# A change to a kernel

A Trainium2 kernel in raw Bass. Each change is traced through the code before it is run; then its result is given, and at the end why.

## The inputs

From the reference program:

~~~python
kernel_name = 'mk_xattn_ffn_d2_seqx_r8_f9e1e2'
~~~

The reference program's inputs, by name, type and shape:

~~~text
x: float32 [8, 128, 256]
ctx_2048: float32 [8, 128, 256]
L0_xattn_theta_w: float32 [64, 128]
L0_xattn_theta_b: float32 [64]
L0_xattn_phi_w: float32 [64, 128]
L0_xattn_phi_b: float32 [64]
L0_xattn_g_w: float32 [64, 128]
L0_xattn_g_b: float32 [64]
L0_xattn_ln_gamma: float32 [64, 256]
L0_xattn_ln_beta: float32 [64, 256]
L0_xattn_out_w: float32 [128, 64]
L0_xattn_out_b: float32 [128]
L0_ffn_w_gate: float32 [1024, 256]
L0_ffn_w_up: float32 [1024, 256]
L0_ffn_w_down: float32 [256, 1024]
L1_xattn_Wq: float32 [256, 256]
L1_xattn_bq: float32 [256]
L1_xattn_Wkv: float32 [256, 512]
L1_xattn_bkv: float32 [512]
L1_xattn_Wp: float32 [256, 256]
L1_xattn_bp: float32 [256]
L1_ffn_w1: float32 [1024, 256]
L1_ffn_b1: float32 [1024]
L1_ffn_gamma: float32 [1024]
L1_ffn_beta: float32 [1024]
L1_ffn_w2: float32 [256, 1024]
L1_ffn_b2: float32 [256]
~~~

## The kernel

This version passes the check below. Parts that the changes do not touch are left out, as marked.

~~~python
from contextlib import ExitStack
import numpy as np
import concourse.bass as bass
from concourse import mybir
ALU = mybir.AluOpType
ACT = mybir.ActivationFunctionType
AX = mybir.AxisListType
F32 = mybir.dt.float32
BF16 = mybir.dt.bfloat16
I16 = mybir.dt.int16
P = 128
T = 8
NP = T // 2
D = 256
F = 1024
FC = F // P
L = 64
H = 16
HD = D // H
NK = T * P
SLOT = 64
EPS = 1e-5
QMIN = 1e-8
LN255 = float(np.log(255.0))
TINY = 2.0 ** -100
U = T * H
RND_LAG = 2
MOVE_LAG = 3
DVE_MOVE_LAG = 4
TR_LAG = 5
AV_LAG = 7
O_LAG = 6
PROJ_LAG = 9
TOKEN_BANKS = (0, 1, 6, 7)
MOVE_EVERY = 5
GATE_BANKS = (4, 5, 0, 1)
UP_BANKS = (6, 7, 2, 3)
ROWS = ["bq", "bk", "bp", "b2"]
WIDE_ROWS = ["b1", "gamma", "beta"]
def projected_at(u):
    t, r = divmod(u - PROJ_LAG, H)
    return t - 1 if r == 0 and 1 <= t < T else None
def by_dve(u):
    return u % MOVE_EVERY == 0
def moved_by_dve(u):
    return u // MOVE_EVERY + 1
def build(nc, x, ctx_in, att_w, out_w, gam_bet, cols, ident, hada, blk, rows, wide_rows, w_gate, w_up, w_down,
          wq, wkv, wp, w1, w2, out):
    with ExitStack() as stack:
        def sb(name, shape, dt=F32):
            return stack.enter_context(nc.sbuf_tensor(name, shape, dt))
        def sem(name):
            return stack.enter_context(nc.semaphore(name))
        xs = sb("xs", [P, T, D])
        cx = sb("cx", [P, T, D])
        xc = sb("xc", [P, T, D])
        x1 = sb("x1", [P, T, D])
        xn = sb("xn", [P, T, D])
        x2, x3 = xc, xs
        attw = sb("attw", [P, 3 * L])
        outw = sb("outw", [P, P])
        gb = sb("gb", [P, 2, D])
        col = sb("col", [P, 6])
        idf = sb("idf", [P, P])
        idb = sb("idb", [P, P], BF16)
        h128 = sb("h128", [P, P])
        half_mean = sb("half_mean", [P, P])
        ones = sb("ones", [P, P])
        mhalf = sb("mhalf", [P, T])
        row = sb("row", [P, len(ROWS) * D])
        rowv = {n: row[:, D * i:D * i + D] for i, n in enumerate(ROWS)}
        wqs = sb("wqs", [P, 2, D])
        wkvs = sb("wkvs", [P, 2, 2 * D])
        wps = sb("wps", [P, 2, D])
        stage = sb("stage", [P, 2, 2 * F])
        tern = sb("tern", [P, 5, 2 * F], BF16)
        wint = sb("wint", [P, 2 * F], I16)
        wsum = sb("wsum", [P, 5])
        wmean = sb("wmean", [P, 5])
        wrec = sb("wrec", [P, 5])
        st = sb("st", [P, T, 2, 6])
        mv = sb("mv", [P, 4, T, 2])
        ve = sb("ve", [P, 4, T])
        rstd = sb("rstd", [P, 4, T])
        small = sb("small", [P, 24, T])
        am, amr, sd, fac, ymx, ycl, yrc, yqs, ydq, nmr = (small[:, i, :] for i in range(10))
        fsum, fneg, fsq, fvar, frs, fnrs = (small[:, i, :] for i in range(10, 16))
        ra = sb("ra", [P, 9 * 1024])
        thph = ra[:, 0:2048].rearrange("p (j n) -> p j n", j=NP)
        gsb = ra[:, 2048:2560].rearrange("p (b n) -> p b n", b=2)
        prob = ra[:, 2560:4608].rearrange("p (b n) -> p b n", b=2)
        probT = ra[:, 4608:6656].rearrange("p (b n) -> p b n", b=2)
        tx = ra[:, 6656:7168].rearrange("p (b n) -> p b n", b=2)
        hh = ra[:, 7168:7680].rearrange("p (b n) -> p b n", b=2)
        hh2 = ra[:, 7680:8192].rearrange("p (b n) -> p b n", b=2)
        kT = ra[:, 0:4096].bitcast(BF16).rearrange("p (j n) -> p j n", j=H // 2)
        qT = ra[:, 4096:8192].bitcast(BF16).rearrange("p (t j n) -> p t j n", t=T, j=H // 2)
        vq = ra[:, 8192:9216].bitcast(BF16).rearrange("p (t n) -> p t n", t=T)
        rb = sb("rb", [P, 12 * 1024])
        ctxT = rb[:, 0:2048].rearrange("p (c n) -> p c n", c=2)
        vT = rb[:, 2048:4096].rearrange("p (c n) -> p c n", c=2)
        vi = rb[:, 4096:5120].bitcast(I16).rearrange("p (c n) -> p c n", c=2)
        vb = rb[:, 5120:6144].bitcast(BF16).rearrange("p (c n) -> p c n", c=2)
        kb = rb[:, 6144:6656]
        ki = rb[:, 6656:6912].bitcast(I16)
        kh = rb[:, 7168:7680]
        kr1 = rb[:, 7680:8192]
        k3 = [rb[:, 8192 + 1024 * b:9216 + 1024 * b].bitcast(BF16) for b in range(2)]
# ... lines 109 to 148 left out
        def bank(b, n=1):
            return ps[:, b * 512:(b + n) * 512]
        def bank16(b):
            return bank(b).bitcast(BF16)
# ... lines 153 to 165 left out
        w_abs, w_tot, w_scale, w_int, w_tern = (sem(n) for n in ("w_abs", "w_tot", "w_scale", "w_int", "w_tern"))
# ... lines 167 to 175 left out
        xq_done, xq_tr, xq_tr_sb = sem("xq_done"), sem("xq_tr"), sem("xq_tr_sb")
# ... lines 177 to 179 left out
        y_ps, y_scale, y_int, y_bf, y_tr, y_tr_sb, dn_ps, x2_done = (
            sem(n) for n in ("y_ps", "y_scale", "y_int", "y_bf", "y_tr", "y_tr_sb", "dn_ps", "x2_done"))
        q_pad = [sem(f"q_pad{b}") for b in range(2)]
        qz_zero = sem("qz_zero")
        n_tr, n_tr_sb, q_ps, q_four, q_tr, q_tr_sb = (
            sem(n) for n in ("n_tr", "n_tr_sb", "q_ps", "q_four", "q_tr", "q_tr_sb"))
        q_quant = sem("q_quant")
        s_ps, s_max, s_bias, s_exp, s_round, s_tr, s_tr_dve, s_tr_act, s_av = (
            sem(n) for n in ("s_ps", "s_max", "s_bias", "s_exp", "s_round", "s_tr", "s_tr_dve", "s_tr_act", "s_av"))
        o_norm, o_tr, o_tr_sb, p_ps, x3_done, x2b = (
            sem(n) for n in ("o_norm", "o_tr", "o_tr_sb", "p_ps", "x3_done", "x2b"))
        f_ps, f_h, f_gelu, f_mean, f_sq, f_rstd, f_norm, f_gamma, f_scale, f_int, f_bf, f_tr, f_tr_sb, f_dn, f_out, x3b = (
            sem(n) for n in ("f_ps", "f_h", "f_gelu", "f_mean", "f_sq", "f_rstd", "f_norm", "f_gamma", "f_scale",
                             "f_int", "f_bf", "f_tr", "f_tr_sb", "f_dn", "f_out", "x3b"))
        wp_set = sem("wp_set")
# ... lines 195 to 198 left out
        GATE, UP, DOWN, W1, W2 = range(5)
# ... lines 200 to 212 left out
        def _(sp):
# ... lines 214 to 225 left out
            sp.wait_ge(q_four, NP)
            sp.dma_start(wide, wide_rows.to_broadcast([P, wide.shape[1]])).then_inc(ld_wide, 16)
            sp.wait_ge(qz_zero, 1)
            for t in range(T):
                sp.wait_ge(q_tr_sb, t + 1)
# ... lines 231 to 233 left out
                    r = slice(SLOT * e, SLOT * e + SLOT)
                    sp.dma_start(qz[t % 2][r, :, e, :], qT[r, t, :, :]).then_inc(q_pad[t % 2], 16)
            for t in range(T):
                sp.wait_ge(f_out, t + 1)
                sp.dma_start(o_d[:, t, :], xn[:, t, :]).then_inc(out_done, 16)
            sp.wait_ge(out_done, 16 * T)
        @block.gpsimd
        def _(pool):
            link_n = [0]
            def link(ins):
                link_n[0] += 1
                ins.then_inc(pool_link, 1)
                pool.wait_ge(pool_link, link_n[0])
            def rsqrt(src, tmp, dst, n, done):
                link(nc.gpsimd.tensor_scalar(tmp, src, EPS, 1.0, ALU.add, ALU.mult))
                nc.gpsimd.tensor_tensor(dst, tmp, mhalf[:, 0:n], ALU.pow).then_inc(done, 1)
            def ln(stage_i, j):
                pool.wait_ge(ln_stats, NP * stage_i + j + 1)
                rsqrt(mv[:, stage_i, 2 * j:2 * j + 2, 1], ve[:, stage_i, 2 * j:2 * j + 2],
                      rstd[:, stage_i, 2 * j:2 * j + 2], 2, ln_rstd)
            nc.gpsimd.memset(mhalf[:, :], -0.5)
            nc.gpsimd.memset(ones[:, :], 1.0).then_inc(const_set, 1)
            pool.wait_ge(const_set, 1)
            pool.dma_start(row[:, :], rows.to_broadcast([P, row.shape[1]])).then_inc(ld_row, 16)
            for j in range(NP):
                ln(0, j)
            for j in range(NP):
                pool.wait_ge(ld_x[j], 16)
                pool.wait_ge(ld_c[j], 16)
                nc.gpsimd.tensor_tensor(pair(xc, j), pair(xs, j), pair(cx, j), ALU.add).then_inc(xc_set, 1)
            for j in range(NP):
                pool.wait_ge(a_var, j + 1)
                rsqrt(mst[:, j % 2, 1:2], mst[:, j % 2, 2:3], mst[:, j % 2, 3:4], 1, a_rstd)
            for b in range(2):
                v = k3[b].rearrange("p (a s d) -> p a s d", s=4, d=HD)
                nc.gpsimd.memset(v[:, :, 3, :], 0.0).then_inc(k_zero, 1)
            for j in range(NP):
                v = k3[j % 2].rearrange("p (a s d) -> p a s d", s=4, d=HD)
                pool.wait_ge(k_hi, j + 1)
                h3 = kh.rearrange("p (a d) -> p a d", d=HD)
                r3 = kr1.rearrange("p (a d) -> p a d", d=HD)
                link(nc.gpsimd.tensor_tensor(r3, h3, v[:, :, 0, :], ALU.subtract))
                link(nc.gpsimd.tensor_copy(v[:, :, 1, :], r3))
                nc.gpsimd.tensor_tensor(v[:, :, 2, :], r3, v[:, :, 1, :], ALU.subtract).then_inc(k_three, 1)
            for j in range(NP):
                ln(1, j)
            for hf in range(2):
                for level in range(3):
                    n = 3 * hf + level
                    if level == 0:
                        pool.wait_ge(gu_out, FC * (hf + 1))
                    if n >= 1:
                        pool.wait_ge(mix_sum, n)
                        pool.wait_ge(mix_dif, n)
                    src, dst = mixing(hf, level)
                    nc.gpsimd.tensor_tensor(dst[:, :, 1], src[:, :, 0], src[:, :, 1], ALU.subtract).then_inc(mix_dif, 1)
            for j in range(NP):
                ln(2, j)
            for j in range(NP):
                pool.wait_ge(x2_done, 2 * j + 2)
                pool.wait_ge(ld_row, 16)
                nc.gpsimd.tensor_tensor(pair(x1, j), pair(x2, j),
                                        rowv["bp"].unsqueeze(1).to_broadcast([P, 2, D]), ALU.add).then_inc(x2b, 1)
            pool.wait_ge(q_ps, NP)
            nc.gpsimd.memset(rb[:, 0:2048], 0.0).then_inc(qz_zero, 1)
            def x3_b2(t):
                pool.wait_ge(x3_done, t + 1)
                nc.gpsimd.tensor_tensor(x1[:, t, :], x3[:, t, :], rowv["b2"], ALU.add).then_inc(x3b, 1)
            for u in range(U):
                t, h = divmod(u, H)
# ... lines 304 to 311 stand in the diff
            def f_minus_mean(t):
                pool.wait_ge(f_gelu, t + 1)
                nc.gpsimd.tensor_scalar(fneg[:, t:t + 1], fsum[:, t:t + 1], -1.0 / F, None, ALU.mult).then_inc(f_mean, 1)
            def f_gammas(t):
                pool.wait_ge(f_norm, t + 1)
                pool.wait_ge(ld_wide, 16)
                nc.gpsimd.tensor_tensor(hw[t], hw[t], rowv["gamma"], ALU.mult).then_inc(f_gamma, 1)
            def f_rstds(t):
                pool.wait_ge(f_sq, t + 1)
                c = slice(t, t + 1)
                link(nc.gpsimd.tensor_scalar(fvar[:, c], fsq[:, c], 1.0 / F, EPS, ALU.mult, ALU.add))
                link(nc.gpsimd.tensor_tensor(frs[:, c], fvar[:, c], mhalf[:, 0:1], ALU.pow))
                nc.gpsimd.tensor_tensor(fnrs[:, c], frs[:, c], fneg[:, c], ALU.mult).then_inc(f_rstd, 1)
            for t in range(T + 1):
                if t < T:
                    f_minus_mean(t)
                if t == 0:
                    ln(3, NP - 1)
                    x3_b2(T - 1)
                if t >= 1:
                    f_gammas(t - 1)
                if t < T:
                    f_rstds(t)
        @block.scalar
        def _(act):
            A = nc.scalar.activation
            act.dma_start(idf[:, :], ident).then_inc(ld_const, 16)
            act.dma_start(col[:, :], cols).then_inc(ld_const, 16)
            act.dma_start(gb[:, :, :], gam_bet).then_inc(ld_const, 16)
            act.dma_start(outw[:, :], out_w).then_inc(ld_const, 16)
            act.dma_start(half_mean[:, :], blk).then_inc(ld_const, 16)
            act.dma_start(h128[:, :], hada).then_inc(ld_const, 16)
            act.wait_ge(ld_const, 96)
            nc.scalar.activation(idb[:, :], idf[:, :], ACT.Copy).then_inc(idb_set, 1)
            def thph_out(j):
                act.wait_ge(a_thph, j + 1)
                b = bank(4 + j % 2)
                A(thph[:, j, 0:D], b[:, 0:D], ACT.Identity, bias=col[:, 0:1])
                A(thph[:, j, D:2 * D], b[:, D:2 * D], ACT.Identity, bias=col[:, 1:2]).then_inc(a_thph_sb, 1)
            def exps(j):
                act.wait_ge(a_max, j + 1)
                if j >= 2:
                    act.wait_ge(a_pT, j - 1)
                for i in range(4):
                    ins = A(prob[:, j % 2, D * i:D * i + D], bank(2 * (j % 2), 2)[:, D * i:D * i + D], ACT.Exp,
                            bias=nmax[:, j % 2, i:i + 1], accum_out=psm[:, j % 2, i:i + 1])
                ins.then_inc(a_exp, 1)
            def pT_out(j):
                act.wait_ge(a_pT, j + 1)
                if j >= 2:
                    act.wait_ge(a_tx, j - 1)
                A(probT[:, j % 2, 0:512], bank(2 * (j % 2)), ACT.Copy).then_inc(a_pT_act, 1)
            def tx_out(j):
                act.wait_ge(a_tx, j + 1)
                if j >= 2:
                    act.wait_ge(a_h, j - 1)
                A(tx[:, j % 2, :], bank(7)[:, D * (j % 2):D * (j % 2) + D], ACT.Identity,
                  bias=col[:, 2:3]).then_inc(a_tx_sb, 1)
            def w_sums(i):
                act.wait_ge(ld_w[i], 16)
                A(tern[:, i, :], wslot(i), ACT.Abs, accum_out=wsum[:, i:i + 1]).then_inc(w_abs, 1)
            def w_round(i):
                act.wait_ge(w_scale, i + 1)
                if i >= 1:
                    act.wait_ge(w_tern, i)
                A(wint[:, :], wslot(i), ACT.Identity, scale=wrec[:, i:i + 1]).then_inc(w_int, 1)
            for j in range(2):
                thph_out(j)
            exps(0)
            exps(1)
# ... lines 382 to 404 left out
            def kT_out(t):
# ... lines 406 to 408 left out
                A(kT[:, :, P * t:P * t + P], bank16(4 + t % 2).rearrange("p (j n) -> p j n", j=H // 2),
# ... lines 410 to 452 left out
            def qT_out(t):
                act.wait_ge(q_tr, t + 1)
                A(qT[:, t, :, :], bank16(4 + t % 2).rearrange("p (j n) -> p j n", j=H // 2),
                  ACT.Copy).then_inc(q_tr_sb, 1)
# ... lines 457 to 463 left out
            def o_out(t):
# ... lines 465 to 467 left out
                A(oT[:, t % 2, :, :], bank(7 if t == T - 1 else 6)[:, 0:D].rearrange("p (c n) -> p c n", c=2),
                  ACT.Copy).then_inc(o_tr_sb, 1)
            for u in range(U + MOVE_LAG):
                if u < U:
# ... lines 472 to 477 left out
                    A(esc[u % 3], bank(2 * (u % 3), 2), ACT.Exp, bias=eb[:, u % 3:u % 3 + 1], scale=sq[:, t, h:h + 1],
                      accum_out=es[:, t % 2, h:h + 1]).then_inc(s_exp, 1)
                w = u - MOVE_LAG
                if 0 <= w < U and not by_dve(w):
# ... lines 482 to 485 left out
                tp = projected_at(w + TR_LAG)
                if tp is not None:
# ... lines 488 to 499 left out
            def f_round(t):
                act.wait_ge(f_scale, t + 1)
                if t >= 2:
                    act.wait_ge(f_bf, t - 1)
# ... lines 504 to 516 left out
        def _(dve):
# ... lines 518 to 652 left out
            def v_out(c):
                dve.wait_ge(v_tr, c + 1)
                V.tensor_copy(vq[:, :, P * c:P * c + P],
                              bank16(6 + c).rearrange("p (t n) -> p t n", t=T)).then_inc(v_tr_sb, 1)
# ... lines 657 to 666 left out
            def w_clip(i):
                dve.wait_ge(w_int, i + 1)
                V.tensor_scalar(tern[:, i, :], wint[:, :], 1.0, -1.0, ALU.min, ALU.max).then_inc(w_tern, 1)
# ... lines 670 to 688 left out
            def xqT_out(j, n, b):
                dve.wait_ge(xq_tr, n + 1)
                V.tensor_copy(xqT[:, :, D * j:D * j + D], b.rearrange("p (c n) -> p c n", c=2)).then_inc(xq_tr_sb, 1)
# ... lines 692 to 704 left out
            for j in range(NP):
# ... lines 706 to 708 left out
                if j >= 1:
                    xqT_out(j - 1, j - 1, bank16((j - 1) % 2)[:, 0:512])
            xqT_out(NP - 1, NP - 1, bank16((NP - 1) % 2)[:, 0:512])
# ... lines 712 to 752 left out
            def y_to_bf(t):
                dve.wait_ge(y_int, t + 1)
                if t >= 2:
                    dve.wait_ge(y_tr, t - 1)
                V.tensor_scalar(yb[:, t % 2, :], yi[:, t % 2, :], 127.0, None, ALU.min).then_inc(y_bf, 1)
            def yT_out(t):
                dve.wait_ge(y_tr, t + 1)
                if t >= 2:
                    dve.wait_ge(dn_ps, t - 1)
                V.tensor_copy(yT[:, t % 2, :], bank16(4 + t % 2)).then_inc(y_tr_sb, 1)
            def y_residual(t):
                dve.wait_ge(dn_ps, t + 1)
                V.scalar_tensor_tensor(out=x2[:, t, :], in0=bank(6 + t % 2)[:, 0:D], scalar=ydq[:, t:t + 1],
                                       in1=x1[:, t, :], op0=ALU.mult, op1=ALU.add).then_inc(x2_done, 1)
            for t in range(T + 2):
                if 1 <= t <= T:
                    y_to_bf(t - 1)
                if t < T:
                    y_scales(t)
                if t == 1 or t == 4:
                    w_scales(3 if t == 1 else 4)
                if 1 <= t <= T:
                    yT_out(t - 1)
                if t >= 2:
                    y_residual(t - 2)
                if t == 2 or t == 5:
                    w_clip(3 if t == 2 else 4)
            def q_quant4(j):
                dve.wait_ge(q_ps, j + 1)
                link(quantise_rows(bank(2 + j % 2).rearrange("p (b n) -> p b n", b=2), rowv["bq"], j, 0.25,
                                   sq[:, 2 * j:2 * j + 2, :].rearrange("p t h -> p (t h)"), ki))
                if j >= 2:
                    dve.wait_ge(q_tr, 2 * (j - 1))
                v = k3[j % 2].rearrange("p (a s d) -> p a s d", s=4, d=HD)
                kq = ki.rearrange("p (a d) -> p a d", d=HD)
                for s in range(4):
                    ins = V.tensor_scalar(v[:, :, s, :], kq, 127.0, -127.0, ALU.min, ALU.max)
                ins.then_inc(q_four, 1)
            for j in range(NP):
                dve.wait_ge(x2_done, 2 * j + 2)
                ln_statistics(2, j, x2)
            for j in range(NP):
                ln_apply(2, j, x2)
            for j in range(NP):
                q_quant4(j)
            dve.wait_ge(ld_qpw, 32)
            for k in range(2):
                ins = V.tensor_scalar(wps[:, k, :], wps[:, k, :], va[:, 1, k:k + 1], None, ALU.mult)
            ins.then_inc(wp_set, 1)
            def o_scale(t):
                dve.wait_ge(s_av, H * t + H)
                if t >= 1:
                    dve.wait_ge(o_norm, t)
                link(V.reciprocal(er[:, :], es[:, t % 2, :]))
                V.tensor_tensor(osb[:, t, :].rearrange("p (h d) -> p h d", h=H),
                                bank(7)[:, 0:D].rearrange("p (h d) -> p h d", h=H),
                                er[:, :].unsqueeze(2).to_broadcast([P, H, HD]), ALU.mult).then_inc(o_norm, 1)
            def o_residual(t):
                dve.wait_ge(p_ps, t + 1)
                dve.wait_ge(x2b, t // 2 + 1)
                V.tensor_tensor(x3[:, t, :], bank(7 if t == T - 1 else 6)[:, 0:D], x1[:, t, :],
                                ALU.add).then_inc(x3_done, 1)
            def f_tokens(j):
                quantise_tokens(j, 127.0, NP + j)
                tj = slice(2 * j, 2 * j + 2)
                link(V.tensor_scalar(sd[:, tj], am[:, tj], wmean[:, W1:W1 + 1], 1.0 / 127.0, ALU.mult, ALU.mult))
            for u in range(U + DVE_MOVE_LAG):
                if u < U:
                    dve.wait_ge(s_ps, u + 1)
                    if u >= 3:
# ... lines 823 to 828 stand in the diff
                    if w >= 3:
                        dve.wait_ge(s_av, w - 2)
                    V.tensor_copy(rT[w % 3], bank16(6)).then_inc(s_tr_dve, 1)
                w = u - RND_LAG
                if 0 <= w < U:
                    dve.wait_ge(s_exp, w + 1)
                    if w >= 3:
                        dve.wait_ge(s_tr, w - 2)
# ... lines 837 to 856 stand in the diff
                dve.wait_ge(f_ps, t + 1)
                V.scalar_tensor_tensor(out=hw[t], in0=bank(2 + 2 * (t % 2), 2), scalar=sd[:, t:t + 1],
                                       in1=rowv["b1"], op0=ALU.mult, op1=ALU.add).then_inc(f_h, 1)
            def f_scales(t):
                dve.wait_ge(f_gamma, t + 1)
                link(V.tensor_tensor(hw[t], hw[t], rowv["beta"], ALU.add))
                c = slice(t, t + 1)
                link(V.tensor_reduce(ymx[:, c], hw[t], AX.X, ALU.max, apply_absolute_value=True))
                link(V.tensor_scalar(ycl[:, c], ymx[:, c], EPS, None, ALU.max))
                link(V.reciprocal(nmr[:, c], ycl[:, c]))
                V.tensor_scalar(fac[:, c], ycl[:, c], wmean[:, W2:W2 + 1], 1.0 / 127.0, ALU.mult, ALU.mult)
                V.tensor_scalar(yrc[:, c], nmr[:, c], 127.0, None, ALU.mult).then_inc(f_scale, 1)
            def f_to_bf(t):
                dve.wait_ge(f_int, t + 1)
                if t >= 2:
                    dve.wait_ge(f_tr, t - 1)
                V.tensor_scalar(yb[:, t % 2, :], yi[:, t % 2, :], 127.0, None, ALU.min).then_inc(f_bf, 1)
            def fT_out(t):
                dve.wait_ge(f_tr, t + 1)
                if t >= 2:
                    dve.wait_ge(f_dn, t - 1)
                V.tensor_copy(yT[:, t % 2, :], bank16(t % 2)).then_inc(f_tr_sb, 1)
            def f_residual(t):
                dve.wait_ge(f_dn, t + 1)
                dve.wait_ge(x3b, t + 1)
                V.scalar_tensor_tensor(out=xn[:, t, :], in0=bank(6 + t % 2)[:, 0:D],
                                       scalar=fac[:, t:t + 1], in1=x1[:, t, :], op0=ALU.mult,
                                       op1=ALU.add).then_inc(f_out, 1)
            for t in range(T + 5):
# ... lines 886 to 891 stand in the diff
                if t == 1:
                    ln_apply(3, NP - 1, x3)
                    f_tokens(NP - 1)
                if t == 3:
                    xqT_out(NP - 1, 2 * NP - 1, bank16(TOKEN_BANKS[NP - 1])[:, 0:512])
                if 2 <= t < T + 2:
                    f_scales(t - 2)
                if 3 <= t < T + 3:
                    f_to_bf(t - 3)
                if 4 <= t < T + 4:
                    fT_out(t - 4)
                if t >= 5:
                    f_residual(t - 5)
        @block.tensor
        def _(pe):
            M = nc.tensor.matmul
            TR = nc.tensor.transpose
            def project(j):
                if j == 0:
                    pe.wait_ge(ld_att, 16)
                pe.wait_ge(ld_c[j], 16)
                pe.wait_ge(ln_out, j + 1)
                if j >= 2:
                    pe.wait_ge(a_thph_sb, j - 1)
                b = bank(4 + j % 2)
                for i in range(2):
                    M(b[L * i:L * i + L, 0:D], attw[:, 0:L], cx[:, 2 * j + i, :], start=True, stop=True)
                for i in range(2):
                    ins = M(b[L * i:L * i + L, D:2 * D], attw[:, L:2 * L], xn[:, 2 * j + i, :], start=True, stop=True)
                ins.then_inc(a_thph, 1)
            def values1(j):
                if j >= 1:
                    pe.wait_ge(a_g_sb, j)
                g = bank(6)[:, D * (j % 2):D * (j % 2) + D]
                for i in range(2):
                    for s in range(2):
                        o = (2 * i + s) * L
                        ins = M(g[:, o:o + L], xn[:, 2 * j + i, P * s:P * s + P], attw[:, 2 * L:3 * L],
                                start=True, stop=True)
                ins.then_inc(a_g, 1)
            def scores1(j):
                pe.wait_ge(a_thph_sb, j + 1)
                if j >= 2:
                    pe.wait_ge(a_pT_act, j - 1)
                    pe.wait_ge(a_pT_dve, j - 1)
                b = bank(2 * (j % 2), 2)
                for i in range(2):
                    r = slice(L * i, L * i + L)
                    for s in range(2):
                        o = (2 * i + s) * D
                        ins = M(b[:, o:o + D], thph[r, j, P * s:P * s + P], thph[r, j, D:2 * D], start=True, stop=True)
                ins.then_inc(a_sc, 1)
            def prob_transposes(j):
                pe.wait_ge(ld_const, 96)
                pe.wait_ge(a_norm, j + 1)
                b = bank(2 * (j % 2), 2)
                for i in range(2):
                    for s in range(2):
                        for c in range(2):
                            o = (2 * i + s) * D + P * c
                            ins = TR(b[:, o:o + P], prob[:, j % 2, (2 * i + c) * D + P * s:(2 * i + c) * D + P * s + P],
                                     idf[:, :])
                ins.then_inc(a_pT, 1)
            def attend1(j):
                pe.wait_ge(a_pT_act, j + 1)
                pe.wait_ge(a_pT_dve, j + 1)
                pe.wait_ge(a_g_sb, j + 1)
                if j >= 1:
                    pe.wait_ge(a_tx_sb, j)
                b = bank(7)[:, D * (j % 2):D * (j % 2) + D]
# ... lines 962 to 1030 left out
            def v_transposes(c):
                pe.wait_ge(v_q, c + 1)
                pe.wait_ge(v_sb, 2)
                for t in range(T):
                    ins = TR(bank16(6 + c)[:, P * t:P * t + P], vb[:, c, P * t:P * t + P], idb[:, :])
# ... lines 1036 to 1045 left out
            def head_transposes(t, src, ready, freed, freed_at, done):
# ... lines 1047 to 1050 left out
                for jj in range(H // 2):
                    o = (t % 2) * 1024 + jj * P
                    ins = TR(bank16(4 + t % 2)[:, jj * P:jj * P + P], src[:, o:o + P], idb[:, :])
# ... lines 1054 to 1077 left out
            def token_transposes(j, n, b):
                pe.wait_ge(xq_done, n + 1)
                if 2 <= n < NP:
                    pe.wait_ge(xq_tr_sb, n - 1)
                for c in range(2):
                    for i in range(2):
                        ins = TR(b[:, D * c + P * i:D * c + P * i + P], tokens(n)[:, D * i + P * c:D * i + P * c + P],
                                 idb[:, :])
                ins.then_inc(xq_tr, 1)
# ... lines 1087 to 1093 left out
            def gate_up(n):
                hf, c = divmod(n, FC)
                if c == 0:
                    pe.wait_ge(xq_tr_sb, 2 * hf + 2)
                if n == 2:
                    pe.wait_ge(sb_done, NP)
                    pe.wait_ge(xq_tr_sb, NP)
# ... lines 1101 to 1118 left out
            def wide_transposes(t, ready, freed, b, done):
                pe.wait_ge(ready, t + 1)
                if t >= 2:
                    pe.wait_ge(freed, t - 1)
                for c in range(FC):
                    ins = TR(b[:, P * c:P * c + P], yb[:, t % 2, P * c:P * c + P], idb[:, :])
                ins.then_inc(done, 1)
            def down(t, w, ready, freed, b, done):
                pe.wait_ge(ready, t + 1)
                if t >= 2:
                    pe.wait_ge(freed, t - 1)
                for c in range(FC):
                    ins = M(b, yT[:, t % 2, P * c:P * c + P], tern[:, w, D * c:D * c + D], start=(c == 0),
                            stop=(c == FC - 1))
                ins.then_inc(done, 1)
            pe.wait_ge(k_hat, NP)
            for j in range(NP):
                token_transposes(j, j, bank16(j % 2)[:, 0:512])
                gate_scale(j)
            pe.wait_ge(w_tern, 2)
            pe.wait_ge(w_scale, 3)
            pe.wait_ge(k_tr_sb, T)
            for n in range(2 * FC):
                gate_up(n)
            pe.wait_ge(gu_out, 2 * FC)
            for t in range(T + 2):
                if t < T:
                    hadamard(t)
                if t == 1 or t == 4:
                    i = 3 if t == 1 else 4
                    pe.wait_ge(w_abs, i + 1)
                    if t == 4:
                        pe.wait_ge(x2_done, 2)
                    M(bank(7)[:, 256 + i:257 + i], ones[:, :], wsum[:, i:i + 1], start=True,
                      stop=True).then_inc(w_tot, 1)
                if 1 <= t <= T:
                    if t == 1:
                        pe.wait_ge(w_tern, 3)
                    wide_transposes(t - 1, y_bf, y_tr_sb, bank16(4 + (t - 1) % 2), y_tr)
                if t >= 2:
                    if t == 3 or t == 5:
                        pe.wait_ge(w_scale, 4 if t == 3 else 5)
                    down(t - 2, DOWN, y_tr_sb, x2_done, bank(6 + t % 2)[:, 0:D], dn_ps)
            def n_transposes(j):
                pe.wait_ge(ln_out, 2 * NP + j + 1)
                if j >= 2:
                    pe.wait_ge(n_tr_sb, j - 1)
                for c in range(2):
                    for i in range(2):
                        ins = TR(bank(j % 2)[:, D * c + P * i:D * c + P * i + P], xn[:, 2 * j + i, P * c:P * c + P],
                                 idf[:, :])
                ins.then_inc(n_tr, 1)
            def q_project(j):
                pe.wait_ge(ld_qpw, 32)
                pe.wait_ge(n_tr_sb, j + 1)
                if j >= 2:
                    pe.wait_ge(q_four, j - 1)
                for i in range(2):
                    t = 2 * j + i
                    for k in range(2):
                        ins = M(bank(2 + j % 2)[:, D * i:D * i + D], xn3T[:, k, P * t:P * t + P], wqs[:, k, :],
                                start=(k == 0), stop=(k == 1))
                ins.then_inc(q_ps, 1)
            for j in range(NP):
                n_transposes(j)
                q_project(j)
                if j >= 1:
                    for i in range(2):
                        t = 2 * (j - 1) + i
                        head_transposes(t, k3[(j - 1) % 2], q_four, q_tr_sb, t - 1, q_tr)
            for t in (T - 2, T - 1):
                head_transposes(t, k3[(NP - 1) % 2], q_four, q_tr_sb, t - 1, q_tr)
            def scores(u):
                t, h = divmod(u, H)
                if h == 0:
                    pe.wait_ge(q_pad[t % 2], 32 * (t // 2 + 1))
                if u >= 3:
                    pe.wait_ge(s_exp, u - 2)
                for hf in range(2):
                    ins = M(bank(2 * (u % 3) + hf), qz[t % 2][:, h // 2, h % 2, :], kT[:, h // 2, 512 * hf:512 * hf + 512],
                            start=True, stop=True)
                ins.then_inc(s_ps, 1)
            def moved(u):
                if by_dve(u):
                    pe.wait_ge(s_tr_dve, moved_by_dve(u))
                else:
                    pe.wait_ge(s_tr_act, u + 1 - moved_by_dve(u))
# ... lines 1206 to 1214 stand in the diff
                    ins = TR(bank16(6)[:, P * c:P * c + P], rq[u % 3][:, P * c:P * c + P], idb[:, :])
                ins.then_inc(s_tr, 1)
            def attend(u):
                t, h = divmod(u, H)
                moved(u)
                if h == 0 and t >= 1:
                    pe.wait_ge(o_norm, t)
                for c in range(T):
                    ins = M(bank(7)[:, HD * h:HD * h + HD], rT[u % 3][:, P * c:P * c + P],
                            vq[:, c, HD * h:HD * h + HD], start=(c == 0), stop=(c == T - 1))
                ins.then_inc(s_av, 1)
            def o_transposes(t):
                pe.wait_ge(o_norm, t + 1)
                for c in range(2):
                    ins = TR(bank(7 if t == T - 1 else 6)[:, P * c:P * c + P], osb[:, t, P * c:P * c + P], idf[:, :])
                ins.then_inc(o_tr, 1)
            def o_project(t):
                pe.wait_ge(o_tr_sb, t + 1)
                for k in range(2):
# ... lines 1234 to 1256 stand in the diff
                    pe.wait_ge(f_h, t - 1)
                for hf in range(2):
                    for k in range(2):
# ... lines 1260 to 1284 stand in the diff
    a = {k: np.ascontiguousarray(v) for k, v in inputs.items()}
    f32 = np.float32
    def chunks(w, n):
        return np.ascontiguousarray(w.reshape(n, P, -1).transpose(1, 0, 2))
    def twice(v):
        return np.concatenate([v, v], axis=0)
    had = np.array([[1.0]], f32)
    for _ in range(7):
        had = np.block([[had, had], [had, -had]]).astype(f32)
    bv = a["L1_xattn_bkv"][D:]
    row_of = {"bq": "L1_xattn_bq", "bp": "L1_xattn_bp", "b2": "L1_ffn_b2", "b1": "L1_ffn_b1",
              "gamma": "L1_ffn_gamma", "beta": "L1_ffn_beta"}
    arrays = {
        "x": a["x"], "ctx_in": a["ctx_2048"],
        "att_w": np.concatenate([a["L0_xattn_theta_w"].T, a["L0_xattn_phi_w"].T, a["L0_xattn_g_w"].T], axis=1),
        "out_w": twice(a["L0_xattn_out_w"].T),
        "gam_bet": np.stack([twice(a["L0_xattn_ln_gamma"]), twice(a["L0_xattn_ln_beta"])], axis=1),
        "cols": np.stack([twice(a["L0_xattn_theta_b"]), twice(a["L0_xattn_phi_b"]), twice(a["L0_xattn_g_b"]),
                          a["L0_xattn_out_b"], bv[:P], bv[P:]], axis=1),
        "ident": np.eye(P, dtype=f32),
        "hada": had,
        "blk": np.kron(np.eye(2), np.full((L, L), 1.0 / L)).astype(f32),
        "rows": np.concatenate([a["L1_xattn_bkv"][:D] if n == "bk" else a[row_of[n]] for n in ROWS])[None, :],
        "wide_rows": np.concatenate([a[row_of[n]] for n in WIDE_ROWS])[None, :],
        "w_gate": chunks(a["L0_ffn_w_gate"].T, 2).reshape(P, -1),
        "w_up": chunks(a["L0_ffn_w_up"].T, 2).reshape(P, -1),
        "w_down": chunks(a["L0_ffn_w_down"].T, FC).reshape(P, -1),
        "wq": chunks(a["L1_xattn_Wq"], 2), "wkv": chunks(a["L1_xattn_Wkv"], 2), "wp": chunks(a["L1_xattn_Wp"], 2),
        "w1": chunks(a["L1_ffn_w1"].T, 2).reshape(P, -1),
        "w2": chunks(a["L1_ffn_w2"].T, FC).reshape(P, -1),
    }
    arrays = {k: np.ascontiguousarray(v) for k, v in arrays.items()}
    nc = bacc.Bacc("TRN2", target_bir_lowering=False, num_devices=1)
    args = [nc.dram_tensor(k, v.shape, mybir.dt.from_np(v.dtype), kind="ExternalInput").ap() for k, v in arrays.items()]
    out = nc.dram_tensor("out", (T, P, D), F32, kind="ExternalOutput").ap()
    build(nc, *args, out)
    r = run_bass_kernel_spmd(nc, [arrays], core_ids=[0])
    return r.results[0]["out"]
~~~

## The check

Each version is built for the chip and then run in the instruction-level simulator with its race detector on. The run must end, and the outputs must be finite and agree with the reference within bounds. A version can fail by a data race, a semaphore race, a deadlock, NaN or inf, wrong values, a read of memory that it has not written, or a refusal by the build. The simulator fills memory that was never written with NaN and refuses most reads of bytes that still belong to an earlier tile. The race detector takes semaphore waits and drains, with what follows from them, as order. Queue order serves between TensorE's matmuls and transposes, except in the row-tile case below; on another engine it does not order a compute instruction's write after an earlier compute instruction's read, whatever the distance. It also counts as data races, when nothing orders them, two engines on one PSUM bank and 32-partition quadrant, reads included; two matmuls from different row tiles of one tiling mode into one bank and quadrant; and two Pool instructions in which different Q7 cores both read or both write the same 16 partitions, the cores being counted from each operand's start partition. A wait on an engine's compute instruction covers its earlier compute instructions. Most reads of SBUF or PSUM bytes last written under another tensor's name are refused, padding included.

## Change 1, to the kernel above

~~~diff
--- before.py
+++ after.py
@@ -304,8 +304,8 @@
                 pool.wait_ge(s_max, u + 1)
                 nc.gpsimd.tensor_scalar(eb[:, u % 3:u % 3 + 1], nm[:, u % 3:u % 3 + 1], sq[:, t, h:h + 1],
                                         LN255, ALU.mult, ALU.add).then_inc(s_bias, 1)
-                if projected_at(u - 1) is not None:
-                    x3_b2(projected_at(u - 1))
+                if projected_at(u - 3) is not None:
+                    x3_b2(projected_at(u - 3))
                 tl = projected_at(u - 2)
                 if tl is not None and tl % 2 == 1:
                     ln(3, tl // 2)
@@ -823,6 +823,8 @@
                         dve.wait_ge(s_bias, u - 2)
                     V.tensor_reduce(nm[:, u % 3:u % 3 + 1], bank(2 * (u % 3), 2), AX.X, ALU.max,
                                     negate=True).then_inc(s_max, 1)
+                if projected_at(u - 1) is not None:
+                    o_residual(projected_at(u - 1))
                 w = u - DVE_MOVE_LAG
                 if 0 <= w < U and by_dve(w):
                     dve.wait_ge(s_tr, w + 1)
@@ -837,20 +839,17 @@
                     V.tensor_scalar(rq[w % 3], esc[w % 3], 255.0, TINY, ALU.min, ALU.max).then_inc(s_round, 1)
                 if u >= H + O_LAG and (u - O_LAG) % H == 0:
                     o_scale((u - O_LAG) // H - 1)
-                if projected_at(u) is not None:
-                    o_residual(projected_at(u))
-                tl = projected_at(u - 1)
+                tl = projected_at(u - 2)
                 if tl is not None and tl % 2 == 1:
                     dve.wait_ge(x3_done, tl + 1)
                     ln_statistics(3, tl // 2, x3)
-                tl = projected_at(u - 3)
+                tl = projected_at(u - 4)
                 if tl is not None and tl % 2 == 1:
                     ln_apply(3, tl // 2, x3)
-                tl = projected_at(u - 5)
+                tl = projected_at(u - 6)
                 if tl is not None and tl % 2 == 1:
                     f_tokens(tl // 2)
-            o_scale(T - 1)
-            for j in range(NP - 1):
+            for j in (0, 1):
                 xqT_out(j, NP + j, bank16(TOKEN_BANKS[j])[:, 0:512])
             dve.wait_ge(ld_wide, 16)
             def f_bias(t):
@@ -886,6 +885,8 @@
                 if t < T:
                     f_bias(t)
                 if t == 0:
+                    o_scale(T - 1)
+                    xqT_out(2, NP + 2, bank16(TOKEN_BANKS[2])[:, 0:512])
                     o_residual(T - 1)
                     dve.wait_ge(x3_done, T)
                     ln_statistics(3, NP - 1, x3)
@@ -1206,9 +1207,7 @@
             def round_transposes(u):
                 pe.wait_ge(s_round, u + 1)
                 if projected_at(u + TR_LAG - 1) is not None:
-                    pe.wait_ge(o_tr_sb, projected_at(u + TR_LAG - 1) + 1)
-                elif projected_at(u + TR_LAG - 2) is not None:
-                    pe.wait_ge(x3_done, projected_at(u + TR_LAG - 2) + 1)
+                    pe.wait_ge(x3_done, projected_at(u + TR_LAG - 1) + 1)
                 elif u >= 1:
                     moved(u - 1)
                 for c in range(T):
@@ -1234,23 +1233,6 @@
                     ins = M(bank(7 if t == T - 1 else 6)[:, 0:D], oT[:, t % 2, k, :], wps[:, k, :], start=(k == 0),
                             stop=(k == 1))
                 ins.then_inc(p_ps, 1)
-            pe.wait_ge(q_four, NP)
-            pe.wait_ge(q_tr_sb, T)
-            pe.wait_ge(x2_done, T)
-            pe.wait_ge(wp_set, 1)
-            for u in range(U + AV_LAG):
-                if u < U:
-                    scores(u)
-                if 0 <= u - TR_LAG < U:
-                    round_transposes(u - TR_LAG)
-                if 0 <= u - AV_LAG < U:
-                    attend(u - AV_LAG)
-                if projected_at(u) is not None:
-                    moved(u - TR_LAG)
-                    o_transposes(projected_at(u))
-                if projected_at(u - 1) is not None:
-                    moved(u - TR_LAG)
-                    o_project(projected_at(u - 1))
             def widen(t):
                 pe.wait_ge(xq_tr_sb, NP + t // 2 + 1)
                 if t >= 2:
@@ -1260,25 +1242,43 @@
                         ins = M(bank(2 + 2 * (t % 2) + hf), xqT[:, k, P * t:P * t + P],
                                 tern[:, W1, F * k + 512 * hf:F * k + 512 * hf + 512], start=(k == 0), stop=(k == 1))
                 ins.then_inc(f_ps, 1)
-            pe.wait_ge(s_exp, U)
-            pe.wait_ge(w_tern, 5)
-            for j in range(NP - 1):
-                token_transposes(j, NP + j, bank16(TOKEN_BANKS[j])[:, 0:512])
-            for t in range(T + 4):
+            pe.wait_ge(q_four, NP)
+            pe.wait_ge(q_tr_sb, T)
+            pe.wait_ge(x2_done, T)
+            pe.wait_ge(wp_set, 1)
+            for u in range(U + AV_LAG):
+                if u < U:
+                    scores(u)
+                if projected_at(u - 1) is not None:
+                    o_project(projected_at(u - 1))
+                if u == U + 3:
+                    pe.wait_ge(s_exp, U)
+                    for j in (0, 1):
+                        token_transposes(j, NP + j, bank16(TOKEN_BANKS[j])[:, 0:512])
+                if u == U + 5:
+                    pe.wait_ge(w_tern, 5)
+                    widen(0)
+                if 0 <= u - TR_LAG < U:
+                    round_transposes(u - TR_LAG)
+                if 0 <= u - AV_LAG < U:
+                    attend(u - AV_LAG)
+                if projected_at(u) is not None:
+                    moved(u - TR_LAG)
+                    o_transposes(projected_at(u))
+            token_transposes(2, NP + 2, bank16(TOKEN_BANKS[2])[:, 0:512])
+            o_transposes(T - 1)
+            o_project(T - 1)
+            for t in range(1, T + 5):
                 if t < T:
                     widen(t)
-                if t == 0:
-                    o_transposes(T - 1)
-                    o_project(T - 1)
                 if t == 3:
                     token_transposes(NP - 1, 2 * NP - 1, bank16(TOKEN_BANKS[NP - 1])[:, 0:512])
-                    pe.wait_ge(xq_tr_sb, NP + 2)
-                if 3 <= t < T + 3:
-                    wide_transposes(t - 3, f_bf, f_tr_sb, bank16((t - 3) % 2), f_tr)
-                if t == 4:
+                if 4 <= t < T + 4:
+                    wide_transposes(t - 4, f_bf, f_tr_sb, bank16(t % 2), f_tr)
+                if t == 5:
                     pe.wait_ge(xq_tr_sb, 2 * NP)
-                if t >= 4:
-                    down(t - 4, W2, f_tr_sb, f_out, bank(6 + t % 2)[:, 0:D], f_dn)
+                if t >= 5:
+                    down(t - 5, W2, f_tr_sb, f_out, bank(6 + (t - 5) % 2)[:, 0:D], f_dn)
 def kernel(**inputs):
     import concourse.bacc as bacc
     from concourse.bass_utils import run_bass_kernel_spmd
~~~

### Trace

1. The hunks in order.
 - Pool: `x3_b2` moves from `projected_at(u - 1)` to `projected_at(u - 3)` (x1, `x3_done`, `x3b`).
 - DVE head: `o_residual(projected_at(u - 1))` is added after the max reduce and before the DVE move (bank 6, x3, `p_ps`, `x3_done`).
 - DVE tail: the old `o_residual` at `projected_at(u)` goes. Statistics, apply and tokens move one trip later. `o_scale(T - 1)` and `xqT_out(2)` leave the place after the loop.
 - DVE final loop: both land at `t == 0`.
 - PE `round_transposes`: at `projected_at(u + TR_LAG - 1)` the wait becomes `x3_done` instead of `o_tr_sb`, and the `elif` branch goes.
 - PE main loop: it moves below `widen`. `o_project` runs before `round_transposes`, its `moved` wait is dropped, and token transposes and `widen(0)` enter the loop at U+3 and U+5.
 - PE final loop: it starts at 1, transposes and `down` come one trip later, and the bank indices are shifted.

2. Numbers for `projected_at`. `divmod(u - 9, 16)` with remainder 0 and quotient 1..7 gives u = 25, 41, 57, 73, 89, 105, 121 for tokens 0..6. `round_transposes(v)` runs at PE trip v+5, so its special wait falls where v+4 is one of those: v = 21, 37, 53, 69, 85, 101, 117.

3. Bank 6 at the first projection. PE trip 25 runs `round_transposes(20)`, then `moved(20)`, then `o_transposes(0)` into bank 6. PE trip 26 runs `scores(26)`, then `o_project(0)`, which waits `o_tr_sb` for 1, so ACT has finished reading the transposes. `round_transposes(21)` follows and waits `x3_done` for 1, so DVE has finished reading the projection. Does the dropped `moved` matter? `o_project` overwrites bank 6 after `moved(20)` was already waited in trip 25, and no round transpose now stands between. The order of bank 6 holds.

4. Can trip 26 complete? ACT handles `tp = projected_at(w + TR_LAG)` at w = 20, its trip 23, with `exp(23)` already issued ahead of it. `scores(26)` needs `s_exp` 24, which that gives. Head 20 is a multiple of 5, so DVE moves it at its trip 24, waiting `s_tr` 21; PE trip 25 supplies that. DVE trip 25 has w = 21, which is not a multiple of 5, so nothing is moved there. Its round of 23 needs `s_exp` 24 and `s_tr` 21, both available. DVE trip 26 does max(26), then `o_residual(0)` waiting `p_ps` 1, which `o_project(0)` gives. Then `x3_done` reaches 1 and PE passes. This one runs through.

5. Pool around there. `x3_b2(0)` comes at Pool trip 28, after the bias of head 28, and waits `x3_done` 1, already met by DVE trip 26. For token 1, `ln(3, 0)` is reached at Pool trip 43 and the DVE statistics at DVE trip 43 after max(43); DVE at 43 does not wait for a bias beyond 41 there. `ln_apply` follows at 45. `x3_b2(1)` at 44 needs `x3_done` 2, from DVE trip 42. The Pool shift is consistent.

6. Question: does DVE ever wait, before its residual, for the round transposes which now wait for that residual? The residual for projection trip p runs at DVE trip p+1. The held transposes are head v = p-4. DVE moves head w at trip w+4, so if it is a DVE head it is moved at trip p, one trip before the residual. The condition is that p-4 is a multiple of `MOVE_EVERY = 5`. Heads 21, 37, 53, 69 are not. Head 85 is.

7. Token 4, p = 89, in detail. DVE trip 89: `w = u - DVE_MOVE_LAG` = 85, `by_dve(85)` is true, so `dve.wait_ge(s_tr, w + 1)` waits for 86. `s_tr` is incremented once per `round_transposes`, so 86 needs `round_transposes(85)`.
 PE trip 90: `scores(90)`, `o_project(4)`, then `round_transposes(85)`. `projected_at(85 + 5 - 1)` = `projected_at(89)` = 4, so it does `pe.wait_ge(x3_done, 5)` before any transpose is issued.
 `x3_done` 5 comes from `o_residual(4)`, whose only issue in the new loop is `if projected_at(u - 1) is not None` with u = 90, that is DVE trip 90.
 DVE is parked in trip 89. It cannot reach trip 90.

8. Could anything loosen this cycle? The Trainium skill's PSUM page says the VectorE queue is strict FIFO, so the residual cannot pass the blocked move. `x3_done` is incremented only in `o_residual`, and `o_residual(T - 1)` stands after the loop on the same engine. Residuals 0..3 give 4. On PE, the same skill's TensorE page keeps matmuls in program order, and only weight loads may be pulled ahead; no later transpose can raise `s_tr`. In the old text `round_transposes(85)` waited only `o_tr_sb` 5, with `x3_done` one head later, so the DVE move of head 85 could finish before the residual at the end of trip 89. The changed wait removed that gap. The cycle is closed: DVE waits for `s_tr` 86, PE waits for `x3_done` 5.

9. Is a race met earlier? LN statistics keep `dve.wait_ge(x3_done, tl + 1)`. The residual reads bank 6 after `p_ps` and PE next writes it after `x3_done`. `x3_b2` overwrites x1 for token t after waiting `x3_done`, past the residual's read of it. Each has its own wait. Some ACT lines are left out, but they cannot raise `x3_done`.

10. Remaining places. Tokens 5 and 6 hold heads 101 and 117, not multiples of 5. In the tail, `widen(0)` needs `xq_tr_sb` 5, given by `xqT_out(0)` after the DVE loop. `down` uses banks `6 + (t - 5) % 2`, matching `f_residual`'s `6 + t % 2`. These come after the stall and are never reached.

11. Weighing: the accesses up to trip 89 appear ordered, and the cycle at head 85 does not depend on timing. The forecast is that the run will stop with PE waiting for `x3_done` and DVE waiting for `s_tr`, then ACT and Pool starved.

Verdict before the run: it deadlocks (chance of passing: 3 in 100).

### Result

The version deadlocked.

~~~text
DeadlockException: Deadlock detected!
simulate(): machine quiescent with 52 timeline(s) still parked — deadlock:
  core 0 I-103: parked on SemWait { wait: SyncWait { sync_type: semaphore, id: 197, ant_name: Some("s_ps"), wait_mode: sem_ge_imm, wait_value: Some(96), wait_reg: None }, receive_overhead_ns: 0 }
  core 0 I-1356: parked on SemWait { wait: SyncWait { sync_type: semaphore, id: 202, ant_name: Some("s_tr"), wait_mode: sem_ge_imm, wait_value: Some(87), wait_reg: None }, receive_overhead_ns: 4 }
  core 0 I-3080: parked on SemWait { wait: SyncWait { sync_type: semaphore, id: 202, ant_name: Some("s_tr"), wait_mode: sem_ge_imm, wait_value: Some(86), wait_reg: None }, receive_overhead_ns: 11 }
  core 0 I-459: parked on SemWait { wait: SyncWait { sync_type: semaphore, id: 198, ant_name: Some("s_max"), wait_mode: sem_ge_imm, wait_value: Some(91), wait_reg: None }, receive_overhead_ns: 35 }
[cut]
~~~

## Trying a fix

Step 7 found it: I-3080's `s_tr` 86 is the DVE move of head 85, held by PE's `x3_done` wait. I-1356's 87 is likely ACT's move of 86. Raising `DVE_MOVE_LAG` to 5 puts head 85 in trip 90, behind `o_residual(4)`.

~~~diff
--- before.py
+++ after.py
@@ -27,5 +27,5 @@
 RND_LAG = 2
 MOVE_LAG = 3
-DVE_MOVE_LAG = 4
+DVE_MOVE_LAG = 5
 TR_LAG = 5
 AV_LAG = 7
~~~

Head p-4 moves at DVE trip p+1, after the residual that frees bank 6; head 20 still moves at trip 25, before `o_project(0)`. The 133 trips end before `o_scale` would fire again at 134, and `moved` keeps its counts. The main risk is a second fault in the tail: `xqT_out` and `f_bias(0)` now precede the last `s_av` wait, and the layout of `hw` and `xqT` is left out. Chance of passing: 77 in 100.

The patched version passed the check.

The pass confirms that moving after the residual breaks the cycle; it also shows no fault in the tail, which the forecast feared from left-out layouts. The patched version was not run on a chip. The patch cures the fault and keeps every hunk. It gives up one trip of slack between each DVE move and `attend`. In "head 20 still moves at trip 25" only "still" is false: with a lag of 4 it moved at trip 24.

## Why change 1 failed

A wait that holds an instruction back must not depend on work that stands, in another engine's in-order stream, behind a wait for that same instruction or for one that cannot run before it. The order comes from the code, with the strict FIFO of the VectorE queue that step 8 cites.

Before the change the held transposes waited on `o_tr_sb`, which needs nothing later from DVE.

A chip would hang too (not run): the Trainium skill's page on debugging hangs lists unsatisfiable semaphore waits as a cause.

The trace in hindsight. The forecast of a deadlock was right, and step 7 decided it. The printed messages show the wait for `s_tr` 86 but not PE's wait for `x3_done`, which follows from the code. Step 6's rule holds on a recount: the special trips run from 25 to 121 in steps of 16, the held heads are four lower, and one alone is a multiple of 5. The run settles step 6's question, and its stop agrees with steps 4 and 6, where the earlier held heads run through. Step 9's remark that unprinted ACT lines cannot raise `x3_done` rested on left-out lines; the printed increments are all in `o_residual`, and the deadlock agrees. Step 10's tail was not reached in the failing run; the patched version ran through it and passed.

To carry over. When a wait is moved to a semaphore raised later on another engine, check each trip where that engine, earlier in its own in-order stream, waits, directly or through a third engine, for the held instruction or for one behind it; where work is split by a modulus, try every special trip, since only one may coincide.
